# A change to a kernel

A Trainium2 kernel in Tile. Each change is traced through the code before it is run; then its result is given, and at the end why.

## The inputs

From the reference program:

~~~python
kernel_name = 'mk_sandwich_d1_jaxref_r8_52352d'
_drawn_inputs = setup_inputs
def setup_inputs(seed: int=0):
    np.random.seed(seed)
    _w = jnp.asarray
    def _L0_attn_setup():
        import jax, jax.numpy as jnp
        import numpy as np
        import math
        B, T, E = (2, 256, 256)
        G, QPG, D = (4, 4, 128)
        def sinusoidal_pe(t, d, dtype):
            pos = jnp.arange(t, dtype=jnp.float32)[:, None]
            i = jnp.arange(0, d, 2, dtype=jnp.float32)
            inv_freq = jnp.exp(-(jnp.log(10000.0) * i / d))
            ang = pos * inv_freq
            pe = jnp.zeros((t, d), dtype=jnp.float32)
            pe = pe.at[:, 0::2].set(jnp.sin(ang)).at[:, 1::2].set(jnp.cos(ang))
            return pe.astype(dtype)
        key = jax.random.key(seed)
        ks = jax.random.split(key, 6)
        s = lambda fan_in: 1.0 / math.sqrt(fan_in)
        return {'x': jax.random.normal(ks[0], (B, T, E), dtype=jnp.float32), 'wq': jax.random.uniform(ks[1], (E, G * QPG * D), jnp.float32, -s(E), s(E)), 'bq': jax.random.uniform(ks[2], (G * QPG * D,), jnp.float32, -s(E), s(E)), 'wkv': jax.random.uniform(ks[3], (E, 2 * G * D), jnp.float32, -s(E), s(E)), 'bkv': jax.random.uniform(ks[4], (2 * G * D,), jnp.float32, -s(E), s(E)), 'wo': jax.random.uniform(ks[5], (G * QPG * D, E), jnp.float32, -s(G * QPG * D), s(G * QPG * D))}
    _L0_attn_in = _L0_attn_setup()
    def _L0_ffn_setup():
        import jax, jax.numpy as jnp
        import numpy as np
        H = 256
        F = 176
        E = 64
        TOP_K = 6
        CAP = 64
        SCALE = 1.0
        F_SH = 2 * F
        B, S = (1, 256)
        key = jax.random.key(seed)
        ks = jax.random.split(key, 8)
        s = 0.02
        return {'hidden_states': jax.random.normal(ks[0], (B, S, H), jnp.float32), 'gate_w': jax.random.normal(ks[1], (E, H), jnp.float32) * s, 'w_gate': jax.random.normal(ks[2], (E, H, F), jnp.float32) * s, 'w_up': jax.random.normal(ks[3], (E, H, F), jnp.float32) * s, 'w_down': jax.random.normal(ks[4], (E, F, H), jnp.float32) * s, 'sh_gate': jax.random.normal(ks[5], (F_SH, H), jnp.float32) * s, 'sh_up': jax.random.normal(ks[6], (F_SH, H), jnp.float32) * s, 'sh_down': jax.random.normal(ks[7], (H, F_SH), jnp.float32) * s}
    _L0_ffn_in = _L0_ffn_setup()
    _d = {'L0_attn_x': _L0_attn_in['x'], 'L0_attn_wq': _L0_attn_in['wq'], 'L0_attn_bq': _L0_attn_in['bq'], 'L0_attn_wkv': _L0_attn_in['wkv'], 'L0_attn_bkv': _L0_attn_in['bkv'], 'L0_attn_wo': _L0_attn_in['wo'], 'L0_ffn_gate_w': _L0_ffn_in['gate_w'], 'L0_ffn_w_gate': _L0_ffn_in['w_gate'], 'L0_ffn_w_up': _L0_ffn_in['w_up'], 'L0_ffn_w_down': _L0_ffn_in['w_down'], 'L0_ffn_sh_gate': _L0_ffn_in['sh_gate'], 'L0_ffn_sh_up': _L0_ffn_in['sh_up'], 'L0_ffn_sh_down': _L0_ffn_in['sh_down']}
    _x0 = _d['L0_attn_x']
    _d['L0_attn_x'] = jax.random.normal(jax.random.fold_in(jax.random.key(seed), 1), (8, 512, 256), dtype=_x0.dtype)
    del _x0
    return _d
def setup_inputs(seed=0):
    import zlib
    import numpy as np
    out = dict(_drawn_inputs(seed))
    spreads = {}
    factors = {'L0_attn_bq': 2.822,
     'L0_ffn_gate_w': 3.506,
     'L0_ffn_w_gate': 2.861,
     'L0_ffn_w_up': 2.748,
     'L0_ffn_w_down': 2.758}
    for name, (base, spread) in spreads.items():
        noise = np.random.default_rng([zlib.crc32(name.encode()), seed]).standard_normal(out[name].shape)
        drawn = base * np.exp(spread * noise) if base else spread * noise
        out[name] = jnp.asarray(drawn.astype(out[name].dtype))
    for name, factor in factors.items():
        out[name] = (out[name] * factor).astype(out[name].dtype)
    return out
~~~

## The kernel

This version passes the check below. Parts that the changes do not touch are left out, as marked.

~~~python
import itertools
import math
from contextlib import ExitStack
import concourse.bass as bass
import concourse.tile as tile
from concourse import mybir
from concourse._compat import with_exitstack
from concourse.bass import ds, ts
from concourse.masks import make_identity
F32 = mybir.dt.float32
U32 = mybir.dt.uint32
I32 = mybir.dt.int32
BF16 = mybir.dt.bfloat16
AF = mybir.ActivationFunctionType
ALU = mybir.AluOpType
AX = mybir.AxisListType
P = 128
B, T, E = 8, 512, 256
NT = B * T
NI = T // P
BS = 32
AT = [0, 4, 7, 9]
NB = AT[-1] + 1
NC = E // P
G, QPG, D = 4, 4, 128
NH = G * QPG
NX, F, TOPK, CAP = 64, 176, 6, 64
FC = F // 2
NM = NX // 2
FSH = 2 * F
SH_CHUNKS = [(0, 128), (128, 128), (256, 96)]
EPS = 1e-5
NEG = -3.0e38
BIG = 3.0e38
ROW = E + NX
EARLY = 5
ET_ROWS = EARLY * T
LROW = ROW + NX
@with_exitstack
def sandwich_kernel(ctx, tc, x, wq, bq_t, wkv, bk_t, bv, wo, gate_wt, w_gate, w_up, w_down,
                    sh_gate_t, sh_up_t, sh_down_t, pe_t, out):
    nc = tc.nc
    PSUM = bass.MemoryType.PSUM
    const = ctx.enter_context(tc.tile_pool(name="const", bufs=1))
    dram = ctx.enter_context(tc.tile_pool(name="dram", bufs=1, space=bass.MemoryType.DRAM))
    small = ctx.enter_context(tc.tile_pool(name="small", bufs=4))
    ps_s = ctx.enter_context(tc.tile_pool(name="ps_s", bufs=3, space=PSUM))
    ps_m = ctx.enter_context(tc.tile_pool(name="ps_m", bufs=3, space=PSUM))
    ps_o = ctx.enter_context(tc.tile_pool(name="ps_o", bufs=1, space=PSUM))
    ex_d = [dram.tile([P, NI, NB * BS], F32, tag=f"ex{n}_d", name=f"ex{n}_d") for n in range(2)]
    x1_d = dram.tile([NT, E], F32, tag="x1_d", name="x1_d")
    xg_d = dram.tile([ET_ROWS + 1, ROW], F32, tag="xg_d", name="xg_d")
    y_d = dram.tile([2 * (ET_ROWS + CAP), E], F32, tag="y_d", name="y_d")
    lxg_d = dram.tile([NT - ET_ROWS, LROW], F32, tag="lxg_d", name="lxg_d")
    ly_d = dram.tile([NT - ET_ROWS, E], F32, tag="ly_d", name="ly_d")
    ident = const.tile([P, P], F32, tag="ident", name="ident")
    make_identity(nc, ident)
    mhalf = const.tile([P, NI], F32, tag="mhalf", name="mhalf")
    nc.gpsimd.memset(mhalf, -0.5)
    def norm_scales(tiles, name):
        n = len(tiles)
        st = small.tile([P, n, 6], F32, tag="st", name=f"st_{name}")
        for i in range(n):
            nc.vector.bn_stats(st[:, i, :], tiles[i])
        return scales_of(st, n, name)
    def scales_of(st, n, name):
        mv = small.tile([P, n, 2], F32, tag="mv", name=f"mv_{name}")
        for i in range(n):
            nc.vector.bn_aggr(mv[:, i, :], st[:, i, :])
        ve = small.tile([P, n], F32, tag="ve", name=f"ve_{name}")
        nc.vector.tensor_scalar_add(ve, mv[:, :, 1], EPS)
        rs = small.tile([P, n], F32, tag="rs", name=f"rs_{name}")
        nc.gpsimd.tensor_tensor(rs, ve, mhalf[:, :n], ALU.pow)
        return mv, rs
    def shifts(mv, rs, name):
        shift = small.tile([P, NI], F32, tag="shift", name=f"shift_{name}")
        nc.vector.scalar_tensor_tensor(shift, mv[:, :, 0], -1.0, rs, ALU.mult, ALU.mult)
        return shift
    def scale_on_act(dst, src, rs, shift, i):
        nc.scalar.activation(dst, src, AF.Identity, bias=shift[:, i : i + 1], scale=rs[:, i : i + 1])
    def tiles_of(t):
        return [t[:, i, :] for i in range(NI)]
    def rows_of(d, first):
        return d[first : first + T, :].rearrange("(i p) e -> p i e", p=P)
    def normalize(dst, src, mv, rs, i):
        nc.vector.tensor_scalar(dst, src, mv[:, i, 0:1], rs[:, i : i + 1], ALU.subtract, ALU.mult)
    def on_act(dst, src):
        nc.scalar.copy(dst, src)
    def on_dve(dst, src):
        nc.vector.tensor_copy(dst, src)
    def transpose_rows(dst, rows, name):
        for c in range(NC):
            pt = ps_s.tile([P, T], F32, tag="s", name=f"pt_{name}_{c}")
            for i in range(NI):
                nc.tensor.transpose(pt[:, ts(i, P)], rows[:, i, ts(c, P)], ident)
            (on_act, on_dve)[c](dst[:, c, :], pt)
    with ExitStack() as part:
        def pool(name, bufs):
            return part.enter_context(tc.tile_pool(name=name, bufs=bufs))
# ... lines 100 to 103 left out
        ET = mybir.EngineType
        order = ExitStack()
        order.enter_context(tc.manual_schedule(engines={ET.PE, ET.DVE, ET.Activation, ET.Pool, ET.SP}))
        def load(ap, shape, name):
            t = wpool.tile(shape, F32, tag=name, name=name)
            nc.sync.dma_start(out=t, in_=ap)
            return t
        def load_x(b):
            t = p2.tile([P, NI, E], F32, tag="x", name=f"x_{b}")
            nc.sync.dma_start(out=t, in_=x[ts(b, T), :].rearrange("(i p) e -> p i e", p=P))
            return t
        x_first = load_x(0)
        wkv_sb = load(wkv.rearrange("(c p) (g k d) -> p c g k d", p=P, g=G, k=2), [P, NC, G, 2, D], "wkv_sb")
        bk_sb = load(bk_t, [D, G], "bk_sb")
        bq_sb = load(bq_t, [D, NH], "bq_sb")
        pe_sb = load(pe_t, [D, T], "pe_sb")
        bv_sb = load(bv.partition_broadcast(P), [P, G * D], "bv_sb")
        wq_sb = load(wq.rearrange("(c p) n -> p c n", p=P), [P, NC, NH * D], "wq_sb")
        wo_sb = load(wo.rearrange("(h d) e -> d h e", d=D), [D, NH, E], "wo_sb")
        sg_sb, su_sb = [wpool.tile([P, NC, FSH + NX // 2], F32, tag=name, name=name) for name in ("sg_sb", "su_sb")]
        for half, (t, w) in enumerate(((sg_sb, sh_gate_t), (su_sb, sh_up_t))):
            nc.sync.dma_start(out=t[:, :, :FSH], in_=w.rearrange("(c p) n -> p c n", p=P))
            nc.sync.dma_start(out=t[:, :, FSH:],
                              in_=gate_wt.rearrange("(c p) n -> p c n", p=P)[:, :, ts(half, NX // 2)])
        sd_sb = wpool.tile([P, len(SH_CHUNKS), E], F32, tag="sd_sb", name="sd_sb")
        for n, (f0, fw) in enumerate(SH_CHUNKS):
            nc.sync.dma_start(out=sd_sb[:fw, n, :], in_=sh_down_t[ds(f0, fw), :])
        mask = wpool.tile([P, T], F32, tag="mask", name="mask")
        nc.gpsimd.memset(mask, 0.0)
        nc.gpsimd.affine_select(out=mask, in_=mask, pattern=[[-1, T]], compare_op=ALU.is_ge,
                                fill=NEG, base=T - P, channel_multiplier=1)
        identb = wpool.tile([P, P], BF16, tag="identb", name="identb")
        nc.vector.tensor_copy(identb, ident)
        keyrow = wpool.tile([P, T // 2], F32, tag="keyrow", name="keyrow")
        for half in range(2):
            nc.gpsimd.iota(keyrow[ts(half, NX), :], pattern=[[-1, T // 2]], base=NT - half * (T // 2),
                           channel_multiplier=0, allow_small_or_imprecise_dtypes=True)
        offs = wpool.tile([P, 1], F32, tag="offs", name="offs")
        own = wpool.tile([P, 1], F32, tag="own", name="own")
        for odd in range(2):
            nc.gpsimd.memset(offs[ts(odd, CAP), :], float(NT + odd * (ET_ROWS + CAP)))
            nc.gpsimd.iota(own[ts(odd, CAP), :], pattern=[[0, 1]], base=0, channel_multiplier=1,
                           allow_small_or_imprecise_dtypes=True)
        ones = wpool.tile([P, P], BF16, tag="ones", name="ones")
        nc.gpsimd.memset(ones, 1.0)
        upto = wpool.tile([P, P], BF16, tag="upto", name="upto")
# ... lines 150 to 152 left out
        places = wpool.tile([P, CAP], F32, tag="places", name="places")
        nc.gpsimd.iota(places, pattern=[[1, CAP]], base=1, channel_multiplier=0,
                       allow_small_or_imprecise_dtypes=True)
        turn = wpool.tile([1, NM], F32, tag="turn", name="turn")
        nc.gpsimd.iota(turn, pattern=[[-1, NM]], base=NM, channel_multiplier=0,
                       allow_small_or_imprecise_dtypes=True)
        def zeros():
            zero = p1.tile([P, ROW], F32, tag="hid", name="zero")
            nc.gpsimd.memset(zero, 0.0)
            nc.sync.dma_start(out=xg_d[ET_ROWS : ET_ROWS + 1, :], in_=zero[0:1, :])
            nc.sync.dma_start(out=y_d[ET_ROWS : ET_ROWS + CAP, :], in_=zero[:CAP, :E])
            yield
            for r in range(ET_ROWS + CAP, 2 * (ET_ROWS + CAP), P):
                n = min(P, 2 * (ET_ROWS + CAP) - r)
                nc.sync.dma_start(out=y_d[r : r + n, :], in_=zero[:n, :E])
                yield
        NK = B * NH
        seqs = {}
        live = {}
        po = {}
        def prepare(b):
            s = seqs[b] = {"kt": []}
            def rows():
                s["x"] = load_x(b) if b else x_first
            def scales():
                s["scales"] = norm_scales(tiles_of(s["x"]), f"a{b}")
            def normal():
                mv, rs = s.pop("scales")
                s["xn"] = p1.tile([P, NI, E], F32, tag="xn", name=f"xn_{b}")
                for i in range(NI):
                    normalize(s["xn"][:, i, :], s["x"][:, i, :], mv, rs, i)
            def turn():
                s["xnt"] = p2.tile([P, NC, T], F32, tag="xnt", name=f"xnt_{b}")
                transpose_rows(s["xnt"], s["xn"], f"a{b}")
            def keys(g):
                pk = ps_m.tile([P, T], F32, tag="m", name=f"pk_{b}_{g}")
                for c in range(NC):
                    nc.tensor.matmul(pk, lhsT=wkv_sb[:, c, g, 0, :], rhs=s["xnt"][:, c, :],
                                     start=c == 0, stop=c == NC - 1)
                kt = p2.tile([D, T], F32, tag="kt", name=f"kt_{b}_{g}", bufs=5)
                nc.vector.scalar_tensor_tensor(kt, pk, bk_sb[:, g : g + 1], pe_sb, ALU.add, ALU.add)
                s["kt"].append(kt)
            def values(i):
                if i == 0:
                    s["v"] = p2.tile([P, NI, G * D], F32, tag="v", name=f"v_{b}")
                pv = ps_m.tile([P, G * D], F32, tag="m", name=f"pv_{b}_{i}")
                for c in range(NC):
                    nc.tensor.matmul(pv, lhsT=s["xnt"][:, c, ts(i, P)], rhs=wkv_sb[:, c, :, 1, :],
                                     start=c == 0, stop=c == NC - 1)
                nc.vector.tensor_add(s["v"][:, i, :], pv, bv_sb)
            yield rows
            yield scales
            yield normal
            yield turn
            for g in range(G):
                yield lambda g=g: keys(g)
            for i in range(NI):
                yield lambda i=i: values(i)
        def queries(k):
            b, h = divmod(k, NH)
            pq = ps_m.tile([P, T], F32, tag="m", name=f"pq_{k}")
            for c in range(NC):
                nc.tensor.matmul(pq, lhsT=wq_sb[:, c, ts(h, D)], rhs=seqs[b]["xnt"][:, c, :],
                                 start=c == 0, stop=c == NC - 1)
            qt = p2.tile([D, T], F32, tag="qt", name=f"qt_{k}")
            nc.vector.scalar_tensor_tensor(qt, pq, bq_sb[:, h : h + 1], pe_sb, ALU.add, ALU.add)
            live[k] = {"qt": qt, "e": []}
        def scores(k, i):
            b, h = divmod(k, NH)
            w, l = (i + 1) * P, live[k]
            if i == 0:
                l["least"] = small.tile([P, NI], F32, tag="least", name=f"least_{k}")
                l["total"] = small.tile([P, NI], F32, tag="total", name=f"total_{k}")
            psc = ps_s.tile([P, T], F32, tag="s", name=f"psc_{k}_{i}")
            nc.tensor.matmul(psc[:, :w], lhsT=l["qt"][:, ts(i, P)], rhs=seqs[b]["kt"][h // QPG][:, :w],
                             start=True, stop=True)
            e = p2.tile([P, w], F32, tag=f"e{i}", name=f"e_{k}_{i}")
            nc.vector.tensor_tensor_reduce(
# ... lines 231 to 235 left out
        def weigh(k):
            l = live[k]
            recip = small.tile([P, NI], F32, tag="recip", name=f"recip_{k}")
            nc.vector.reciprocal(recip, l["total"])
            engine = nc.gpsimd if k < NK - 1 else nc.vector
            for n, e in enumerate(l["e"]):
                engine.tensor_scalar(e, e, recip[:, n : n + 1], 1.0, ALU.mult, ALU.mult)
        def turned(k):
            l = live[k]
            eb = p2.tile([P, NI, NB, BS], F32, tag="eb", name=f"eb_{k}", bufs=1)
            for i in range(NI):
                for js in ([0, 1], [2, 3]):
                    js = [j for j in js if j <= i]
                    if not js:
                        continue
                    at, step = AT[js[0]] + i - js[0], AT[js[-1]] - AT[js[0]] - 1
                    blocks = eb[:, :, at : at + step * (len(js) - 1) + 1 : max(step, 1), :]
                    nc.vector.transpose(
                        blocks.rearrange("p c j t -> p j c t"),
                        l["e"][i][:, js[0] * P : (js[-1] + 1) * P].rearrange("p (j c t) -> p j c t", c=NI, t=BS))
            ex = ex_d[k % 2]
            nc.sync.dma_start(out=ex, in_=eb.rearrange("p c n t -> p c (n t)"))
            l["et"] = p2.tile([P, NI, NB, BS], F32, tag="et", name=f"et_{k}")
            for c in range(NI):
                nc.sync.dma_start(out=l["et"][ts(c, BS)].rearrange("s a n t -> s a (n t)"),
                                  in_=ex[:, c, :].rearrange("(a s) f -> s a f", s=BS))
        def turned_at_once(k):
            l = live[k]
            l["et"] = p2.tile([P, NI, NB, BS], F32, tag="et", name=f"et_{k}")
            for j in range(NI):
                pt = ps_s.tile([P, NI, NI, BS], F32, tag="s", name=f"pe_{k}_{j}")
                for i in range(j, NI):
                    nc.tensor.transpose(pt[:, i - j, :, :].rearrange("p a t -> p (a t)"), l["e"][i][:, ts(j, P)], ident)
                (on_act, on_dve)[j % 2](l["et"][:, :, AT[j] : AT[j] + NI - j, :].rearrange("p a n t -> p n a t"),
                                        pt[:, : NI - j, :, :])
        def mix(k):
            b, h = divmod(k, NH)
            l, g = live[k], h // QPG
            pav = ps_m.tile([P, NI, NI, BS], F32, tag="m", name=f"pav_{k}")
            for j in range(NI):
                nc.tensor.matmul(pav[:, :, j:, :], lhsT=seqs[b]["v"][:, j, ts(g, D)],
                                 rhs=l["et"][:, :, AT[j] : AT[j] + NI - j, :], start=j == 0, stop=j == NI - 1)
            l["ao"] = p2.tile([D, T], F32, tag="ao", name=f"ao_{k}")
            on_act(l["ao"].rearrange("d (i a t) -> d i a t", i=NI, a=NI), pav.rearrange("d a i t -> d i a t"))
        def project(k):
            b, h = divmod(k, NH)
            if h == 0:
                po[b] = [ps_o.tile([P, 2, E], F32, tag=f"o{n}", name=f"po_{b}_{n}") for n in range(2)]
            ao = live.pop(k)["ao"]
            for i in range(NI):
                nc.tensor.matmul(po[b][i // 2][:, i % 2, :], lhsT=ao[:, ts(i, P)], rhs=wo_sb[:, h, :],
                                 start=h == 0 and i % 2 == 0, stop=h == NH - 1, skip_group_check=True)
        keys = [None]
        def best(dst, src):
            for r in range(0, CAP, 8):
                nc.vector.max(dst[:, r : r + 8], src)
                if r + 8 < CAP:
                    nc.vector.match_replace(out=src, in_to_replace=dst[:, r : r + 8], in_values=src,
                                            imm_value=0.0)
                yield
        def route(b, xg, l):
            lg = l.pop("lg")
            pg = ps_m.tile([P, NI, NX], F32, tag="m", name=f"pg_{b}")
            for i in range(NI):
                nc.tensor.transpose(pg[:, i, :], lg[:, ts(i, P)], ident[:NX, :NX])
            most = small.tile([P, NI], F32, tag="most", name=f"most_{b}")
            nc.vector.tensor_reduce(most, pg, AX.X, ALU.max, negate=True)
            sc = p1.tile([P, NI, NX], F32, tag="sc", name=f"sc_{b}")
            total = small.tile([P, NI], F32, tag="gtotal", name=f"gtotal_{b}")
# ... lines 305 to 308 left out
            recip = small.tile([P, NI], F32, tag="grecip", name=f"grecip_{b}")
            nc.vector.reciprocal(recip, total)
            top = small.tile([P, NI, 8], F32, tag="top", name=f"top_{b}")
            left = p1.tile([P, NI, NX], F32, tag="sc", name=f"left_{b}")
# ... lines 313 to 321 left out
            chosen = p1.tile([P, NI, NX], BF16, tag="chosen", name=f"chosen_{b}")
            nc.vector.tensor_scalar(chosen, left, 0.0, None, ALU.is_lt)
            if b >= EARLY:
                yield
                pp = ps_m.tile([P, NI + 1, NX], F32, tag="m", name=f"pp_{b}")
# ... lines 327 to 332 left out
                at = table["places"] = p1.tile([P, NI, NX], F32, tag="sc", name=f"places_{b}")
                nc.vector.tensor_add(at, pp[:, :NI, :], base.unsqueeze(1).to_broadcast([P, NI, NX]))
                nc.vector.tensor_mul(at, at, chosen)
                if b + 1 < B:
                    table["base"] = p1.tile([P, NX], F32, tag="base", name=f"base_{b + 1}", bufs=2)
# ... lines 338 to 344 left out
            pc = ps_m.tile([P, 2, P], F32, tag="m", name=f"pc_{b}")
# ... lines 346 to 348 left out
            if b == 0:
                keys[0] = p2.tile([P, CAP + T // 2], F32, tag="keys", name="keys_0")
# ... lines 351 to 354 left out
            keys[0] = p2.tile([P, CAP + T // 2], F32, tag="keys", name=f"keys_{b + 1}")
            yield
            yield from best(keys[0][:, :CAP], now)
        def tables():
            pm = ps_m.tile([NX, CAP], F32, tag="m", name="pm")
            nc.tensor.matmul(pm, lhsT=ident[:, NX:], rhs=keys[0][:, :CAP], start=True, stop=True)
            both = p1.tile([NX, 2 * CAP], F32, tag="both", name="both")
            nc.vector.tensor_copy(both[:, :CAP], keys[0][:NX, :CAP])
            nc.vector.tensor_copy(both[:, CAP:], pm)
            first = p1.tile([NX, CAP], F32, tag="first", name="first")
# ... lines 365 to 368 left out
            pk = ps_m.tile([P, NM], F32, tag="m", name="pslot")
# ... lines 370 to 372 left out
            none = p1.tile([P, NM], F32, tag="none", name="none")
            nc.vector.tensor_scalar(none, pk, 0.0, own, ALU.is_equal, ALU.mult)
            row = p1.tile([P, NM], F32, tag="row", name="row")
            nc.vector.tensor_scalar(row, pk, 0.0, float(ET_ROWS - NT), ALU.is_equal, ALU.mult)
            nc.vector.tensor_sub(row, row, pk)
            idx = p1.tile([P, NM, 2], U32, tag="idx", name="idx")
# ... lines 379 to 381 left out
        def free_slots():
            first, both = table["first"], p1.tile([NX, 2 * CAP], F32, tag="both", name="taken")
            nc.vector.tensor_scalar(both[:, :CAP], first, 0.0, None, ALU.is_gt)
            taken = p1.tile([NX, 1], F32, tag="taken", name="taken_sum")
            nc.vector.tensor_reduce(taken, both[:, :CAP], AX.X, ALU.add)
            nc.vector.tensor_scalar(both[:, CAP:], ident[:NX, :NX], taken, None, ALU.mult)
            onesf = p1.tile([NX, P], F32, tag="onesf", name="onesf")
            nc.vector.memset(onesf, 1.0)
            room = p1.tile([NX, 1], F32, tag="room", name="room")
            nc.vector.tensor_scalar(room, first[:, CAP - 1 :], 0.0, None, ALU.is_equal)
            yield
            pf = ps_m.tile([P, 2, NX], F32, tag="m", name="pfree")
            nc.tensor.matmul(pf[:, 0, :], lhsT=onesf, rhs=both[:, CAP:], start=True, stop=True)
            nc.tensor.matmul(pf[0:1, 1, :], lhsT=room, rhs=ident[:NX, :NX], start=True, stop=True)
            table["base"] = p1.tile([P, NX], F32, tag="base", name=f"base_{EARLY}", bufs=2)
            nc.vector.tensor_copy(table["base"], pf[:, 0, :])
            any_ = p1.tile([1, NM], F32, tag="any", name="any")
            nc.vector.tensor_reduce(any_, pf[0:1, 1, :].rearrange("o (m k) -> o m k", k=2), AX.X, ALU.max)
            yield
            lst = p1.tile([1, 1 + NM], F32, tag="lst", name="lst")
# ... lines 402 to 410 left out
            work = table["work"] = p1.tile([1, 1 + NM], I32, tag="work", name="work")
            nc.vector.tensor_copy(work[:, 0:1], lst[:, 0:1])
            nc.vector.tensor_scalar(lst[:, 1:], lst[:, 1:], -1.0, float(NM), ALU.mult, ALU.add)
            nc.vector.tensor_scalar_min(work[:, 1:], lst[:, 1:], float(NM - 1))
        table, pairs = {}, {}
        def start_pair(m):
            l = pairs[m] = {"m": m}
            l["gx"] = p3.tile([P, ROW], F32, tag="gx", name=f"gx_{m}", bufs=3)
            nc.gpsimd.indirect_dma_start(
                out=l["gx"], out_offset=None, in_=xg_d[:, :],
                in_offset=bass.IndirectOffsetOnAxis(ap=table["idx"][:, m, 0:1], axis=0))
        def load_gate_up(key):
            l = pairs[key]
            m = l["m"]
            l["wgu"] = p3.tile([P, 2, 2, 2, F], F32, name=f"wgu_{key}", **l.get("wgu_at", {"tag": "wgu"}))
            for k, w in enumerate((w_gate, w_up)):
                nc.sync.dma_start(out=l["wgu"][:, :, k, :, :].rearrange("p e c f -> p e (c f)"),
                                  in_=w[ds(m * 2, 2)].rearrange("e (p c) f -> p e (c f)", p=P))
        def load_down(key):
            l = pairs[key]
            m = l["m"]
            l["wd"] = p3.tile([FC, 2, 2, E], F32, name=f"wd_{key}", **l.get("wd_at", {"tag": "wd"}))
            nc.sync.dma_start(out=l["wd"].rearrange("p e c h -> p e (c h)"),
                              in_=w_down[ds(m * 2, 2)].rearrange("e (p c) h -> p e (c h)", p=FC))
        def turn_rows(key):
            l = pairs[key]
            pt = ps_s.tile([P, 2, P], F32, tag="s", name=f"ptx_{key}")
            rows = l["gx"][:, :E].rearrange("s (p c) -> s c p", c=2)
            for c in range(2):
                nc.tensor.transpose(pt[:, c, :], rows[:, c, :], ident)
            l["gxt"] = p3.tile([P, 2, P], F32, tag="gxt", name=f"gxt_{key}")
            on_dve(l["gxt"], pt)
            l["gw"] = p3.tile([P, 2], F32, tag="gw", name=f"gw_{key}", bufs=4)
            nc.vector.tensor_copy(l["gw"], l["gx"][:, E + 2 * key : E + 2 * key + 2])
        def gate_up(key):
            l = pairs[key]
            pgu = ps_m.tile([P, 2, F], F32, tag="m", name=f"pgu_{key}")
            for c in range(2):
                for e in range(2):
                    nc.tensor.matmul(pgu[ts(e, CAP)], lhsT=l["gxt"][:, c, ts(e, CAP)],
                                     rhs=l["wgu"][:, e, :, c, :], start=c == 0, stop=c == 1)
            l["hid"] = p3.tile([P, F], F32, tag="xhid", name=f"hid_{key}")
            nc.scalar.activation(l["hid"], pgu[:, 0, :], AF.Tanh, scale=0.5)
            l["pgu"] = pgu
        def gate_up_hidden(key):
            l = pairs[key]
            pgu = l.pop("pgu")
            nc.vector.scalar_tensor_tensor(l["hid"], l["hid"], 1.0, pgu[:, 0, :], ALU.add, ALU.mult)
            nc.vector.scalar_tensor_tensor(l["hid"], l["hid"], 0.5, pgu[:, 1, :], ALU.mult, ALU.mult)
        def turn_hidden(key):
            l = pairs[key]
            pt = ps_s.tile([P, 2, P], F32, tag="s", name=f"pth_{key}")
            cols = l["hid"].rearrange("s (p c) -> s c p", c=2)
            for c in range(2):
                nc.tensor.transpose(pt[:FC, c, :], cols[:, c, :], ident)
            l["ht"] = p3.tile([FC, 2, P], F32, tag="ht", name=f"ht_{key}")
            on_dve(l["ht"], pt[:FC])
        def down(key):
            l = pairs[key] if key == "late" else pairs.pop(key)
            pd = ps_m.tile([P, E], F32, tag="m", name=f"pd_{key}")
            for c in range(2):
                for e in range(2):
                    nc.tensor.matmul(pd[ts(e, CAP), :], lhsT=l["ht"][:, c, ts(e, CAP)],
                                     rhs=l["wd"][:, e, c, :], start=c == 0, stop=c == 1)
            dd = p3.tile([P, E], F32, tag="dd", name=f"dd_{key}")
            if key == "late":
                l["dd"] = dd
                on_act(dd, pd)
# ... lines 479 to 482 left out
            nc.gpsimd.indirect_dma_start(
                out=y_d[:, :], out_offset=bass.IndirectOffsetOnAxis(ap=table["idx"][:, key, 1:2], axis=0),
                in_=dd, in_offset=None, compute_op=ALU.add)
        def marks(m, scores, places_, name, pool, tag):
            at = small.tile([P, 2, NI, 2], F32, tag="at", name=f"at_{name}")
            for n, t in enumerate((places_, scores)):
                nc.vector.tensor_copy(at[:, n, :, :], t[:, :, ds(m * 2, 2)])
            t = pool.tile([P, 2, NI, 2, CAP], F32, tag=tag, name=f"marks_{name}")
            shape = [P, NI, 2, CAP]
            nc.vector.tensor_tensor(t[:, 0], at[:, 0].unsqueeze(3).to_broadcast(shape),
                                    places.unsqueeze(1).unsqueeze(1).to_broadcast(shape), ALU.is_equal)
            nc.vector.tensor_tensor(t[:, 1], t[:, 0], at[:, 1].unsqueeze(3).to_broadcast(shape), ALU.mult)
            return t[:, 0].rearrange("p i e c -> p i (e c)"), t[:, 1].rearrange("p i e c -> p i (e c)")
        def gather(key, parts):
            pt = ps_s.tile([P, 2, P], F32, tag="s", name=f"ptx_{key}")
            terms = [(xg[:, i, :E].rearrange("s (p c) -> s c p", c=2), mark[:, i, :])
                     for xg, mark in parts for i in range(NI)]
            for c in range(2):
                for n, (rows, mark) in enumerate(terms):
                    nc.tensor.matmul(pt[:, c, :], lhsT=rows[:, c, :], rhs=mark, start=n == 0, stop=n == len(terms) - 1)
            gxt = pairs[key]["gxt"] = p3.tile([P, 2, P], F32, tag="gxt", name=f"gxt_{key}")
            on_dve(gxt, pt)
        def turn_scores(marked, name, pool, tag, bufs=None):
            pt = ps_s.tile([P, T], F32, tag="s", name=f"pgt_{name}")
            for i in range(NI):
                nc.tensor.transpose(pt[:, ts(i, P)], marked[:, i, :], ident)
            gt = pool.tile([P, T], F32, tag=tag, name=f"gt_{name}", bufs=bufs)
            on_act(gt, pt)
            return gt
        def experts():
            yield from tables()
            yield
            yield from free_slots()
            yield
            for m in range(NM + 5):
                if m < NM:
                    start_pair(m)
                for behind_, step in ((5, down), (4, turn_hidden), (3, gate_up), (2, turn_rows),
                                      (1, load_gate_up), (2, load_down)):
                    if 0 <= m - behind_ < NM:
                        step(m - behind_)
                yield
                if 0 <= m - 3 < NM:
                    gate_up_hidden(m - 3)
                if m == NM + 4:
                    pairs["all"] = True
                yield
        def output(b, y, x1):
            mv, rs = norm_scales(tiles_of(y), f"y{b}")
            yield
            shift = shifts(mv, rs, f"y{b}")
            for i in range(NI):
                scale_on_act(y[:, i, :], y[:, i, :], rs, shift, i)
            for i in range(NI):
                nc.gpsimd.tensor_add(x1[:, i, :], x1[:, i, :], y[:, i, :])
            yield
            nc.sync.dma_start(out=rows_of(out, b * T), in_=x1)
            yield
        def finish(b, tags):
            ys = [q.tile([P, NI, E], F32, tag=tag, name=f"y{n}_{b}") for n, (q, tag) in enumerate(tags[:2])]
            for k in range(2):
                nc.sync.dma_start(out=ys[k], in_=rows_of(y_d, k * (ET_ROWS + CAP) + b * T))
            x1 = residual(b, *tags[2])
            yield
            nc.vector.tensor_add(ys[0], ys[0], ys[1])
            yield from output(b, ys[0], x1)
        def residual(b, q, tag):
            x1 = q.tile([P, NI, E], F32, tag=tag, name=f"x1_{b}")
            nc.sync.dma_start(out=x1, in_=rows_of(x1_d, b * T))
            return x1
        def shared(b, xt2, l, banks="mmmmmm"):
            hid = p1.tile([P, len(SH_CHUNKS), T], F32, tag="hid", name=f"hid_{b}")
            banks = iter(banks)
            for n, (f0, fw) in reversed(list(enumerate(SH_CHUNKS))):
                mw = min(P, fw + NX // 2)
                pgu = []
                for w_sb, name in ((sg_sb, "psg"), (su_sb, "psu")):
                    tag = next(banks)
                    pp = {"m": ps_m, "s": ps_s}[tag].tile([P, T], F32, tag=tag, name=f"{name}_{b}_{n}")
                    for c in range(NC):
                        nc.tensor.matmul(pp[:mw, :], lhsT=w_sb[:, c, ds(f0, mw)], rhs=xt2[:, c, :],
                                         start=c == 0, stop=c == NC - 1)
                    pgu.append(pp)
                if fw < P:
                    l["lg"] = p1.tile([NX, T], F32, tag="y", name=f"lg_{b}")
                    on_act(l["lg"][: NX // 2, :], pgu[0][fw:, :])
                    on_act(l["lg"][NX // 2 :, :], pgu[1][fw:, :])
                gs = p2.tile([P, T], F32, tag="gs", name=f"gs_{b}_{n}", bufs=1)
                nc.scalar.activation(gs[:fw, :], pgu[0][:fw, :], AF.Tanh, scale=0.5)
                yield
                nc.vector.scalar_tensor_tensor(gs[:fw, :], gs[:fw, :], 1.0, pgu[0][:fw, :], ALU.add, ALU.mult)
                nc.vector.scalar_tensor_tensor(hid[:fw, n, :], gs[:fw, :], 0.5, pgu[1][:fw, :], ALU.mult, ALU.mult)
                yield
            def products(i, py, first, last):
                for n, (f0, fw) in enumerate(SH_CHUNKS):
                    nc.tensor.matmul(py, lhsT=hid[:fw, n, ts(i, P)], rhs=sd_sb[:fw, n, :], start=first and n == 0,
                                     stop=last and n == len(SH_CHUNKS) - 1, skip_group_check=True)
            if b == B - 1:
                l["py"] = [ps_o.tile([P, 2, E], F32, tag=f"o{n}", name=f"py_{b}_{n}") for n in range(2)]
                for i in range(NI):
                    products(i, l["py"][i // 2][:, i % 2, :], i % 2 == 0, False)
                yield
                return
            y = l["y"] = p1.tile([P, NI, E], F32, tag="y", name=f"y_{b}")
            for n in range(2):
                py = ps_m.tile([P, 2, E], F32, tag="m", name=f"py_{b}_{n}")
                for k in range(2):
                    i = 2 * n + k
                    products(i, py[:, k, :], k == 0, b < EARLY)
                    if b >= EARLY:
                        nc.tensor.matmul(py[:, k, :], lhsT=l["gt"][:, ts(i, P)], rhs=l["dd"], start=False, stop=True,
                                         skip_group_check=True)
                on_act(y[:, ts(n, 2), :], py)
            yield
            nc.sync.dma_start(out=rows_of(y_d, b * T) if b < EARLY else rows_of(ly_d, b * T - ET_ROWS), in_=y)
            yield
        def feed_forward(b):
            xt, sums = seqs[b]["x"], po.pop(b)
            l = {}
            def copies():
                l["o"] = p1.tile([P, NI, E], F32, tag="xn", name=f"o_{b}")
                for n in range(2):
                    nc.scalar.copy(l["o"][:, ts(n, 2), :], sums[n])
            def scales(src, name):
                l["scales"] = norm_scales(tiles_of(src), f"{name}{b}")
            def residual_sums():
                mv, rs = l.pop("scales")
                for i in range(NI):
                    normalize(l["o"][:, i, :], l["o"][:, i, :], mv, rs, i)
                for i in range(NI):
                    nc.gpsimd.tensor_add(xt[:, i, :], xt[:, i, :], l["o"][:, i, :])
            def store():
                nc.sync.dma_start(out=rows_of(x1_d, b * T), in_=xt)
            def rows():
                mv, rs = l.pop("scales")
                l["xg"] = p1.tile([P, NI, ROW], F32, tag="xg", name=f"xg_{b}")
                for i in range(NI):
                    normalize(l["xg"][:, i, :E], xt[:, i, :], mv, rs, i)
            def turn():
                l["xt2"] = p1.tile([P, NC, T], F32, tag="xt2", name=f"xt2_{b}")
                transpose_rows(l["xt2"], l["xg"], f"f{b}")
            def gate():
                l["r"] = route(b, l["xg"], l)
                next(l["r"])
            def shared_gate():
                l["f"] = shared(b, l["xt2"], l, "mmmmss" if b == B - 2 else "mmmmmm")
                next(l["f"])
            def go(which, n=1):
                return lambda: [next(l[which]) for _ in range(n)]
# ... lines 632 to 642 left out
            def mark():
                l["marks"] = marks(table["m"], l["xg"][:, :, E:ROW], table["places"], b, p1, "y")
            def gather_rows():
                gather("late", [(l["xg"], l["marks"][0])])
                l["gt"] = turn_scores(l.pop("marks")[1], b, *((p1, "xn") if b == EARLY else (p2, "kt", 5)))
            def begin_output():
                x1 = residual(b, p1, "xn") if b == EARLY else xt
                l["out"] = output(b, l["y"], x1)
                next(l["out"])
            def down_late():
                down("late")
                l["dd"] = pairs["late"]["dd"]
            steps |= {
                "10A": go("r"), "10B": mark, "10D": gather_rows, "11D": lambda: gate_up("late"),
                "12A": lambda: gate_up_hidden("late"), "12D": lambda: turn_hidden("late"), "13A": down_late,
            }
            if b < B - 2:
                return steps | {"13B": go("f"), "13D": lambda: [next(l["f"]), begin_output()],
                                "14B": go("out"), "15A": go("out")}
            steps["shared"], steps["output"] = go("f"), lambda: next(l["out"]) if "out" in l else begin_output()
            return steps
        def last_part(before, spare):
            b, xt, sums = B - 1, seqs[B - 1]["x"], po.pop(B - 1)
            l = {}
            shared6, output6 = before["shared"], before["output"]
# ... lines 668 to 672 left out
            two = p2.tile([P, 2, NI * E], F32, tag="v", name="o_xt2")
            o, xt2 = two[:, 0].rearrange("p (i e) -> p i e", i=NI), two[:, 1].rearrange("p (c t) -> p c t", c=NC)
            st = small.tile([P, NI, 6], F32, tag="st", name=f"st_f{b}")
            for i in range(NI):
# ... lines 677 to 681 left out
            shift = shifts(mv, rs, f"f{b}")
            nc.sync.dma_start(out=rows_of(x1_d, b * T), in_=xt)
            xg = p1.tile([P, NI, ROW], F32, tag="xg", name=f"xg_{b}")
            for i in range(NI):
                if i % 2:
                    scale_on_act(xg[:, i, :E], xt[:, i, :], rs, shift, i)
                else:
                    normalize(xg[:, i, :E], xt[:, i, :], mv, rs, i)
            transpose_rows(xt2, xg, f"f{b}")
            f = shared(b, xt2, l, "msmsms")
            next(f)
            r = route(b, xg, l)
            next(r)
            shared6()
            next(r)
            next(r)
            next(r)
            marked = marks(table["m"], xg[:, :, E:ROW], table["places"], b, p2, "xnt")
            next(f)
            next(f)
            gather("late", [(xg, marked[0])])
            gt = turn_scores(marked[1], b, p2, "kt", 5)
            next(f)
            gate_up("late")
            next(f)
            gate_up_hidden("late")
            next(f)
            turn_hidden("late")
            next(f)
            down("late")
            py = l["py"]
            for i in range(NI):
                nc.tensor.matmul(py[i // 2][:, i % 2, :], lhsT=gt[:, ts(i, P)], rhs=pairs["late"]["dd"],
                                 start=False, stop=True, skip_group_check=True)
            shared6()
            output6()
            output6()
            mv, rs = norm_scales([py[i // 2][:, i % 2, :] for i in range(NI)], f"y{b}")
            y = p2.tile([P, NI, E], F32, tag="xnt", name=f"y_{b}")
            for n in range(2):
                nc.scalar.copy(y[:, ts(n, 2), :], py[n])
            nc.sync.dma_start(out=rows_of(ly_d, b * T - ET_ROWS), in_=y)
            shift = shifts(mv, rs, f"y{b}")
            for i in range(NI):
                scale_on_act(o[:, i, :], py[i // 2][:, i % 2, :], rs, shift, i)
                nc.vector.tensor_add(xt[:, i, :], xt[:, i, :], o[:, i, :])
                if i % 2:
                    nc.sync.dma_start(out=rows_of(out, b * T)[:, i - 1 : i + 1, :], in_=xt[:, i - 1 : i + 1, :])
            for _ in spare:
                pass
            output6()
        EARLY_TAGS = [(p3, "wgu"), (p3, "wd")]
        def finish_early():
            rows = [finish(b, EARLY_TAGS + [[(p1, "xn"), (p2, "xnt")][b % 2]]) for b in range(EARLY)]
            yield
            for t in range(2 * EARLY + 2):
                for b in range(EARLY):
                    if 0 <= t - 2 * b < 4:
                        next(rows[b])
                yield
        for u in prepare(0):
            u()
        queries(0)
        behind, ahead = {}, iter(())
        routed, zeroing = experts(), zeros()
        twice, finishing = False, False
        FIRST_FREE = (EARLY + 1) * NH + 6
        def side(s, place):
            behind.pop(f"{s}{place}", lambda: None)()
        for k in range(NK):
            b, s = divmod(k, NH)
            active = k >= EARLY * NH + 14
            scores(k, 0)
            scores(k, 1)
            if 0 <= k - 1 < NK - 2:
                turned(k - 1)
            if twice and not finishing:
                next(routed, None)
            scores(k, 2)
            scores(k, 3)
# ... lines 762 to 764 left out
            side(s, "A")
            if k >= 3:
                project(k - 3)
            side(s, "B")
            if active:
                next(routed, None)
            if s == 7:
                next(ahead, lambda: None)()
            if k + 1 < NK:
                queries(k + 1)
            if k >= 2:
                mix(k - 2)
            if active and not finishing:
                next(routed, None)
            if not b:
                next(zeroing, None)
                next(zeroing, None)
            if k == FIRST_FREE:
                work = table["work"]
                table["rest"] = nc.values_load(work[0:1, 0:1], min_val=0, max_val=NM - 1)
                table["m"] = nc.values_load(work[0:1, 1:2], (ET.DVE, ET.SP), min_val=0, max_val=NM - 1)
                pairs["late"] = {"m": table["m"], "wgu_at": {"tag": "wgu_late", "bufs": 1},
                                 "wd_at": {"tag": "wd_late", "bufs": 1}}
                load_gate_up("late")
                load_down("late")
            if s == 2 and b:
                behind = feed_forward(b - 1)
            side(s, "D")
            if s == 5 and b + 1 < B:
                ahead = prepare(b + 1)
            u = next(ahead, None) if 5 <= s else None
            if u:
                u()
            twice = active and k > EARLY * NH + NH
            if twice and not finishing:
                next(routed, None)
            if active and not finishing and "all" in pairs:
                routed, finishing = finish_early(), True
        mix(NK - 2)
        project(NK - 3)
# ... lines 805 to 810 left out
        with tc.For_i(0, table["rest"], 1) as n:
            m = nc.values_load(table["work"][0:1, ds(n + 2, 1)], (ET.DVE, ET.SP), min_val=0, max_val=NM - 1)
            pairs["late"] = {"m": m}
            load_gate_up("late")
            load_down("late")
            parts, gts = [], []
            for b in range(EARLY, B):
                q, tag = [(p1, "hid"), (p2, "v"), (p2, "v")][b - EARLY]
                xg = q.tile([P, NI, LROW], F32, tag=tag, name=f"rest_xg_{b}")
                nc.sync.dma_start(out=xg, in_=rows_of(lxg_d, b * T - ET_ROWS))
                q, tag = [(p1, "y"), (p2, "x"), (p2, "x")][b - EARLY]
                mark, marked = marks(m, xg[:, :, E:ROW], xg[:, :, ROW:], f"rest_{b}", q, tag)
                parts.append((xg, mark))
                gts.append(turn_scores(marked, f"rest_{b}", p2, "kt", 5))
            gather("late", parts)
            gate_up("late")
            gate_up_hidden("late")
            turn_hidden("late")
            down("late")
            for b in range(EARLY, B):
                y = p2.tile([P, NI, E], F32, tag="xnt", name=f"rest_y_{b}")
                nc.sync.dma_start(out=y, in_=rows_of(ly_d, b * T - ET_ROWS))
                for i in range(NI):
                    py = ps_m.tile([P, E], F32, tag="m", name=f"rest_py_{b}_{i}")
                    nc.tensor.matmul(py, lhsT=gts[b - EARLY][:, ts(i, P)], rhs=pairs["late"]["dd"], start=True, stop=True)
                    nc.vector.tensor_add(y[:, i, :], y[:, i, :], py)
                nc.sync.dma_start(out=rows_of(ly_d, b * T - ET_ROWS), in_=y)
                for _ in output(b, y, residual(b, p1, "xn")):
                    pass
def _positions():
    import numpy as np
    f = np.float32
    inv = np.exp(-(np.log(f(10000.0)) * np.arange(0, D, 2, dtype=f) / f(D))).astype(f)
    ang = np.arange(T, dtype=f)[:, None] * inv
    pe = np.zeros((T, D), f)
    pe[:, 0::2], pe[:, 1::2] = np.sin(ang), np.cos(ang)
    return pe.T
def kernel(**inputs):
# ... lines 849 to 872 left out
    for name, v in ins.items():
        v = np.ascontiguousarray(v)
        arrays[f"in_{name}"] = v
        args.append(nc.dram_tensor(f"in_{name}", v.shape, mybir.dt.from_np(v.dtype), kind="ExternalInput").ap())
    args.append(nc.dram_tensor("out_dram", (NT, E), F32, kind="ExternalOutput").ap())
# ... lines 878 to 882 left out
~~~

## The check

Each version is built for the chip and then run in the instruction-level simulator with its race detector on. The run must end, and the outputs must be finite and agree with the reference within bounds. A version can fail by a data race, a semaphore race, a deadlock, NaN or inf, wrong values, a read of memory that it has not written, or a refusal by the build. The simulator fills memory that was never written with NaN and refuses most reads of bytes that still belong to an earlier tile. Tile gives a tile its slot at its first write; tiles of one tag take their slots in the order in which the code first writes them, while other ready work may be reordered; a deadlock over slots is found when the kernel is built. The race detector takes semaphore waits and drains, with what follows from them, as order. Queue order serves between TensorE's matmuls and transposes, except in the row-tile case below; on another engine it does not order a compute instruction's write after an earlier compute instruction's read, whatever the distance. It also counts as data races, when nothing orders them, two engines on one PSUM bank and 32-partition quadrant, reads included; two matmuls from different row tiles of one tiling mode into one bank and quadrant; and two Pool instructions in which different Q7 cores both read or both write the same 16 partitions, the cores being counted from each operand's start partition. A wait on an engine's compute instruction covers its earlier compute instructions. Most reads of SBUF or PSUM bytes last written under another tensor's name are refused, padding included.

## Change 1, to the kernel above

~~~diff
--- before.py
+++ after.py
@@ -33,6 +33,7 @@
 NEG = -3.0e38
 BIG = 3.0e38
 ROW = E + NX
+WARM = 28
 EARLY = 5
 ET_ROWS = EARLY * T
 LROW = ROW + NX
@@ -113,12 +114,16 @@
             nc.sync.dma_start(out=t, in_=x[ts(b, T), :].rearrange("(i p) e -> p i e", p=P))
             return t
         x_first = load_x(0)
+        warm = ps_s.tile([P, T], F32, tag="s", name="warm")
+        for n in range(WARM):
+            nc.tensor.matmul(warm[:, :P], lhsT=ident, rhs=ident, start=True, stop=True)
         wkv_sb = load(wkv.rearrange("(c p) (g k d) -> p c g k d", p=P, g=G, k=2), [P, NC, G, 2, D], "wkv_sb")
         bk_sb = load(bk_t, [D, G], "bk_sb")
         bq_sb = load(bq_t, [D, NH], "bq_sb")
         pe_sb = load(pe_t, [D, T], "pe_sb")
         bv_sb = load(bv.partition_broadcast(P), [P, G * D], "bv_sb")
-        wq_sb = load(wq.rearrange("(c p) n -> p c n", p=P), [P, NC, NH * D], "wq_sb")
+        wq_sb = [load(wq[:, ts(g, QPG * D)].rearrange("(c p) n -> p c n", p=P), [P, NC, QPG * D], f"wq_sb{g}")
+                 for g in range(G)]
         wo_sb = load(wo.rearrange("(h d) e -> d h e", d=D), [D, NH, E], "wo_sb")
         sg_sb, su_sb = [wpool.tile([P, NC, FSH + NX // 2], F32, tag=name, name=name) for name in ("sg_sb", "su_sb")]
         for half, (t, w) in enumerate(((sg_sb, sh_gate_t), (su_sb, sh_up_t))):
@@ -212,7 +217,7 @@
             b, h = divmod(k, NH)
             pq = ps_m.tile([P, T], F32, tag="m", name=f"pq_{k}")
             for c in range(NC):
-                nc.tensor.matmul(pq, lhsT=wq_sb[:, c, ts(h, D)], rhs=seqs[b]["xnt"][:, c, :],
+                nc.tensor.matmul(pq, lhsT=wq_sb[h // QPG][:, c, ts(h % QPG, D)], rhs=seqs[b]["xnt"][:, c, :],
                                  start=c == 0, stop=c == NC - 1)
             qt = p2.tile([D, T], F32, tag="qt", name=f"qt_{k}")
             nc.vector.scalar_tensor_tensor(qt, pq, bq_sb[:, h : h + 1], pe_sb, ALU.add, ALU.add)
@@ -420,18 +425,18 @@
                 out=l["gx"], out_offset=None, in_=xg_d[:, :],
                 in_offset=bass.IndirectOffsetOnAxis(ap=table["idx"][:, m, 0:1], axis=0))
         def load_gate_up(key):
-            l = pairs[key]
+            l, queue = pairs[key], nc.sync if key == "late" else nc.scalar
             m = l["m"]
             l["wgu"] = p3.tile([P, 2, 2, 2, F], F32, name=f"wgu_{key}", **l.get("wgu_at", {"tag": "wgu"}))
             for k, w in enumerate((w_gate, w_up)):
-                nc.sync.dma_start(out=l["wgu"][:, :, k, :, :].rearrange("p e c f -> p e (c f)"),
-                                  in_=w[ds(m * 2, 2)].rearrange("e (p c) f -> p e (c f)", p=P))
+                queue.dma_start(out=l["wgu"][:, :, k, :, :].rearrange("p e c f -> p e (c f)"),
+                                in_=w[ds(m * 2, 2)].rearrange("e (p c) f -> p e (c f)", p=P))
         def load_down(key):
-            l = pairs[key]
+            l, queue = pairs[key], nc.sync if key == "late" else nc.scalar
             m = l["m"]
             l["wd"] = p3.tile([FC, 2, 2, E], F32, name=f"wd_{key}", **l.get("wd_at", {"tag": "wd"}))
-            nc.sync.dma_start(out=l["wd"].rearrange("p e c h -> p e (c h)"),
-                              in_=w_down[ds(m * 2, 2)].rearrange("e (p c) h -> p e (c h)", p=FC))
+            queue.dma_start(out=l["wd"].rearrange("p e c h -> p e (c h)"),
+                            in_=w_down[ds(m * 2, 2)].rearrange("e (p c) h -> p e (c h)", p=FC))
         def turn_rows(key):
             l = pairs[key]
             pt = ps_s.tile([P, 2, P], F32, tag="s", name=f"ptx_{key}")
@@ -517,8 +522,8 @@
             for m in range(NM + 5):
                 if m < NM:
                     start_pair(m)
-                for behind_, step in ((5, down), (4, turn_hidden), (3, gate_up), (2, turn_rows),
-                                      (1, load_gate_up), (2, load_down)):
+                for behind_, step in ((5, down), (3, gate_up), (4, turn_hidden), (2, turn_rows),
+                                      (1, load_gate_up), (3, load_down)):
                     if 0 <= m - behind_ < NM:
                         step(m - behind_)
                 yield
@@ -691,6 +696,8 @@
             f = shared(b, xt2, l, "msmsms")
             next(f)
             r = route(b, xg, l)
+            for _ in spare:
+                pass
             next(r)
             shared6()
             next(r)
@@ -727,8 +734,6 @@
                 nc.vector.tensor_add(xt[:, i, :], xt[:, i, :], o[:, i, :])
                 if i % 2:
                     nc.sync.dma_start(out=rows_of(out, b * T)[:, i - 1 : i + 1, :], in_=xt[:, i - 1 : i + 1, :])
-            for _ in spare:
-                pass
             output6()
         EARLY_TAGS = [(p3, "wgu"), (p3, "wd")]
         def finish_early():
@@ -739,15 +744,22 @@
                     if 0 <= t - 2 * b < 4:
                         next(rows[b])
                 yield
-        for u in prepare(0):
+        units = list(prepare(0))
+        rest = {"0B": units[9:10], "0D": units[10:11], "1B": units[11:12], "1D": units[5:6], "2B": units[6:7],
+                "3B": units[7:8]}
+        for u in units[:5] + units[8:9]:
             u()
         queries(0)
+        assert len(units) == 12
         behind, ahead = {}, iter(())
         routed, zeroing = experts(), zeros()
         twice, finishing = False, False
         FIRST_FREE = (EARLY + 1) * NH + 6
         def side(s, place):
             behind.pop(f"{s}{place}", lambda: None)()
+            if not b:
+                for u in rest.get(f"{s}{place}", ()):
+                    u()
         for k in range(NK):
             b, s = divmod(k, NH)
             active = k >= EARLY * NH + 14
@@ -768,7 +780,7 @@
             side(s, "B")
             if active:
                 next(routed, None)
-            if s == 7:
+            if s == (8 if b == EARLY + 1 else 7):
                 next(ahead, lambda: None)()
             if k + 1 < NK:
                 queries(k + 1)
@@ -792,7 +804,7 @@
             side(s, "D")
             if s == 5 and b + 1 < B:
                 ahead = prepare(b + 1)
-            u = next(ahead, None) if 5 <= s else None
+            u = next(ahead, None) if 5 <= s and (s != 6 or b != EARLY + 1) else None
             if u:
                 u()
             twice = active and k > EARLY * NH + NH
~~~

### Trace

1. The hunks, in order.
 - `WARM = 28`, a module constant.
 - `warm`: a ps_s tile under tag "s", 28 matmuls of `ident` by `ident`.
 - `wq_sb` becomes four tiles `wq_sb0..3` of [P, NC, 512]; `queries` indexes them.
 - `load_gate_up` and `load_down` move to the Activation queue unless the key is "late".
 - In `experts`, `gate_up` goes ahead of `turn_hidden`, and `load_down` runs 3 behind instead of 2.
 - In `last_part`, the drain of `spare` moves up, after `r = route(...)`.
 - `prepare(0)` is listed; some units are postponed through `rest` and `side`.
 - The extra `ahead` step moves from s == 7 to s == 8 for b == EARLY + 1.
 - The regular `ahead` step is skipped at s == 6 for b == EARLY + 1.

2. Warm matmuls. `ident` is written by `make_identity` before them. The output `warm[:, :P]` is 128 fp32 columns, 512 bytes of one bank, and each matmul has start=True. Operands are SBUF, output PSUM: legal. Nothing reads `warm`; its slot passes to a later "s" tile. The next writers of "s" tiles are PE transposes in `transpose_rows`, on the same engine, and MATMULs complete in program order by the Trainium skill's TensorE page. Closed.

3. wq. Old size: 2 * 2048 * 4 = 16384 bytes per partition. New: 4 * (2 * 512 * 4) = 16384. Head h uses tile `h // QPG` at columns `ts(h % QPG, D)`: h = 0 gives tile 0, columns 0..127; h = 6 gives tile 1, columns 256..383, which is global 768 = 6 * 128; h = 15 gives tile 3, 384..511. Each tile is filled by its own `load` before `queries(0)`. Closed.

4. Weight loads on Activation. ACT is an HWDGE issuer for plain copies by the Trainium skill's DMA page. `m` is a Python int for ordinary pairs. The "late" pair's register was loaded for `(ET.DVE, ET.SP)`, and `key == "late"` keeps `nc.sync`. Does an ACT wait on a slot close a cycle? At trip m the order is down(m-5), gate_up(m-3), turn_hidden(m-4), turn_rows(m-2), load_gate_up(m-1), load_down(m-3). Before load_gate_up(m-1) is issued, gate_up(m-3) is already written, so only wgu m-2 and m-1 need live slots. For wd, down(m-5) precedes load_down(m-3), so m-4 and m-3 are live, fewer than before. Pool sizes are left out (lines 100 to 103). Even with a smaller pool for wd, the tile m-3 is wanted only at trip m+2. At the last trips, m = NM+2 loads wd of NM-1 and m = NM+4 uses it.

5. Swap of gate_up and turn_hidden. hid(m-4) is completed by `gate_up_hidden(m-4)` in the second half of trip m-1, so turn_hidden(m-4) still reads finished bytes. The new order keeps hid(m-4) alive while `nc.scalar.activation(l["hid"], ...)` of m-3 starts, needing two "xhid" slots or a wait. With a wait, ACT waits on the PE transposes of m-4, and those do not need hid(m-3); no printed line closes a cycle.

6. Drain of `spare`. `finish_early` uses p3 wgu/wd and p1 xn or p2 xnt. The early pairs are finished when it starts (`"all" in pairs`), and "late" has its own tags. `marks(... p2, "xnt")` comes later in the code. Later `output6()` keeps its place after `shared6()`. Part of last_part is left out; the printed lines show no fault.

7. Postponed units of batch 0. `prepare` yields rows, scales, normal, turn (0..3), keys 0..3 (4..7), values 0..3 (8..11): 12 units, so the assert holds. Run up front: 0..4 and 8. Then 0B: values 1; 0D: values 2; 1B: values 3; 1D: keys 1; 2B: keys 2; 3B: keys 3. `s["kt"]` is appended in order 0, 1, 2, 3. First use of kt[1] is scores(4), after 1D; kt[2] at k = 8; kt[3] at k = 12. `mix(0)` runs at k = 2 and reads v rows 0..3; row 3 was written at k = 1. `side` sees the enclosing `b`, set before each call, and `if not b` limits it to the first batch. The first batch closes.

8. Do the last two hunks still run all twelve units of the next batch? Ordinary b, for instance b = 3: `ahead = prepare(4)` at s = 5, then one unit at each s of 5..15, which is 11, plus the extra at s == 7: 12. Exactly all.
 For b = 6 (EARLY + 1 = 6), preparing batch 7: s = 5 runs rows; s = 6 runs nothing; s = 7 runs scales, the extra not being due; s = 8 runs normal by the extra step, then turn; s = 9 keys 0; 10 keys 1; 11 keys 2; 12 keys 3; 13 values 0; 14 values 1; 15 values 2. That is 11 units. values(3) of batch 7 is left over.

9. Where does the leftover unit run? For b = 7, `5 <= s` fails until s = 5, and `ahead` is not renewed since `b + 1 < B` is false. So at k = 117 (s = 5) the line `u = next(ahead, None)` takes it and `values(3)` writes `s["v"][:, 3, :]`. (The extra at s == 7 would come later still.) The left-out lines 762 to 764 sit in this loop; the old count of 12 was complete from printed lines alone, so nothing there is shown to step `ahead`.

10. Who reads it first? `mix(112)` at k = 114 (b = 7, h = 0) runs j = 0..3 with `lhsT=seqs[b]["v"][:, j, ts(g, D)]`. For j = 3 it reads v_7 row block 3, bytes not written under that tile's name. mix(113) and mix(114) follow at k = 115 and 116, and mix(115) at k = 117 also precedes values(3). The tag "v" rotates, so these bytes hold an earlier batch's v tile, or were never written if the slot is fresh. The write comes later in program order, so no wait can order it before the read. `queries(112)` and `scores(112, ...)` need only xnt and kt, which are complete, so the run reaches this matmul.

11. Weighing. The warm-up, weight split, ACT queue, reordered steps and batch 0 schedule show no fault in printed lines. The batch 7 count is one unit short on every schedule, and its first consequence is a PE read of `v_7[:, 3, :]` before any write to it. Wrong values would only follow if that read were allowed, and the check refuses it. The forecast is a refused read of another tile's or unwritten bytes.

Verdict before the run: it reads memory that it has not written, or goes out of bounds (chance of passing: 4 in 100).

### Result

The version read memory that it had not written, or went out of bounds.

~~~text
RuntimeError: Attempt to read data for sbuf tensor v_7_8977 (id: 1676) accessed memory that's potentially conflicting with
  - v_5_5641 (line 202, id: 1047)
~~~

## Trying a fix

Steps 8 to 10 found this: `v_7_8977` (id 1676) is batch 7's tile, and `v_5_5641` (line 202, id 1047) last wrote its row block 3. A second extra unit in batch 6, at s == 9, supplies the missing twelfth call and keeps the postponed start.

~~~diff
--- before.py
+++ after.py
@@ -781,5 +781,5 @@
             if active:
                 next(routed, None)
-            if s == (8 if b == EARLY + 1 else 7):
+            if s in ((8, 9) if b == EARLY + 1 else (7,)):
                 next(ahead, lambda: None)()
             if k + 1 < NK:
~~~

Batch 7's units now run 1 at s = 5, 1 at 7, 2 at 8, 2 at 9 and 1 at each of 10 to 15: 12. Keys 1 to values 3 return to their former iterations, ahead of `mix(112)`. Keys 0 takes one "m" bank and frees it at once, as `queries` does. A fault hidden behind this one, in the earlier `spare` drain or the Activation queue loads, remains the main risk. Chance of passing: 86 in 100.

The patched version passed the check.

The run confirms the count of twelve with both rescheduling hunks kept; the patched version was not run on a chip. The patch cures the fault and adds no wait by hand. It gives up only the single-unit spacing at `s` = 9. "keeps the postponed start" is false of `rows`, which stays at `s` = 5: `scales`, `normal`, the turn and keys 0 are what come later. No run tested the other hunks alone.

## Why change 1 failed

The deciding rule is the check's own: most reads of SBUF or PSUM bytes last written under another tensor's name are refused, and the read here is one of them. Before the change, eleven regular steps and the extra at `s == 7` ran `values(3)` at `s` = 15, ahead of its first reader.

A chip would be harmed (not run): by the code, `mix(112)` to `mix(115)` precede the write in program order, so no wait can supply the missing rows, and four heads would mix batch 5's value rows into the last query block.

The trace in hindsight. The forecast was right. Step 8 decided it, and steps 9 and 10, which place the late write and the first read, also recount correctly.

The message settles step 10's alternative: the bytes had belonged to an earlier tile and were not unwritten. It does not name the reading instruction; `mix(112)` follows from the code.

Steps 4 and 6 rested partly on left-out lines (the pool sizes and part of `last_part`). The patched version passes with the Activation queue, the `gate_up` swap of step 5, the earlier drain of `spare` and the postponed batch 0 units in place, so those doubts are settled for the simulator only, and for these hunks together. The trace named no second fault.

To carry over. When a change moves or skips steps of a generator that prepares the next batch, count the `next` calls per batch, including the special batch, against the units it yields, and find the first reader of the last unit.
